# A change to a kernel

A Trainium2 kernel in raw Bass. Each change is traced through the code before it is run; then its result is given, and at the end why.

## The inputs

From the reference program:

~~~python
kernel_name = 'mk_rec_standalone_d1_rec_r8_655b7a'
_drawn_inputs = setup_inputs
def setup_inputs(seed: int=0):
    np.random.seed(seed)
    _w = jnp.asarray
    def _rec_inputs():
        import jax
        import jax.numpy as jnp
        _rk = jax.random.key(seed)
        r_x = jax.random.randint(jax.random.fold_in(_rk, 1), (2048, 24), 0, 1000, jnp.int32)
        return r_x
    r_x = _rec_inputs()
    def _L0_rec_setup():
        import jax, jax.numpy as jnp
        import numpy as np
        FIELD_DIMS = [1000] * 24
        OFFSETS = np.concatenate([[0], np.cumsum(FIELD_DIMS)[:-1]]).astype(np.int64)
        NUM_FIELDS = len(FIELD_DIMS)
        EMBED_DIM = 128
        N_ATT_LAYERS = 3
        N_HEADS = 2
        key = jax.random.key(seed)
        ks = jax.random.split(key, 10)
        B = 2048
        F, E = (NUM_FIELDS, EMBED_DIM)
        D = F * E
        x = jax.random.randint(ks[0], (B, F), 0, 1000, dtype=jnp.int64)
        emb_table = jax.random.normal(ks[1], (sum(FIELD_DIMS), E), jnp.float32) * 0.05
        Wq = jax.random.normal(ks[2], (N_ATT_LAYERS, E, E), jnp.float32) * (1.0 / np.sqrt(E))
        Wk = jax.random.normal(ks[3], (N_ATT_LAYERS, E, E), jnp.float32) * (1.0 / np.sqrt(E))
        Wv = jax.random.normal(ks[4], (N_ATT_LAYERS, E, E), jnp.float32) * (1.0 / np.sqrt(E))
        final_w = jax.random.normal(ks[5], (D, 1), jnp.float32) * 0.0001
        W1 = jax.random.normal(ks[6], (D, 32), jnp.float32) * (1.0 / np.sqrt(D))
        b1 = jnp.zeros((32,), jnp.float32)
        W2 = jax.random.normal(ks[7], (32, 32), jnp.float32) * (1.0 / np.sqrt(32))
        b2 = jnp.zeros((32,), jnp.float32)
        W3 = jax.random.normal(ks[8], (32, 1), jnp.float32) * (1.0 / np.sqrt(32))
        b3 = jnp.zeros((1,), jnp.float32)
        return dict(x=x, emb_table=emb_table, Wq=Wq, Wk=Wk, Wv=Wv, final_w=final_w, W1=W1, b1=b1, W2=W2, b2=b2, W3=W3, b3=b3)
    _L0_rec_all = _L0_rec_setup()
    _L0_rec_in = {k: v for k, v in _L0_rec_all.items() if k in ('emb_table', 'Wq', 'Wk', 'Wv', 'final_w', 'W1', 'b1', 'W2', 'b2', 'W3', 'b3')}
    del _L0_rec_all
    return {'r_x': r_x, 'L0_rec_emb_table': _L0_rec_in['emb_table'], 'L0_rec_Wq': _L0_rec_in['Wq'], 'L0_rec_Wk': _L0_rec_in['Wk'], 'L0_rec_Wv': _L0_rec_in['Wv'], 'L0_rec_final_w': _L0_rec_in['final_w'], 'L0_rec_W1': _L0_rec_in['W1'], 'L0_rec_b1': _L0_rec_in['b1'], 'L0_rec_W2': _L0_rec_in['W2'], 'L0_rec_b2': _L0_rec_in['b2'], 'L0_rec_W3': _L0_rec_in['W3'], 'L0_rec_b3': _L0_rec_in['b3']}
def setup_inputs(seed=0):
    import zlib
    import numpy as np
    out = dict(_drawn_inputs(seed))
    spreads = {'L0_rec_b1': (0.0, 0.8), 'L0_rec_b2': (0.0, 0.8)}
    factors = {'L0_rec_emb_table': 8.0,
     'L0_rec_Wq': 8.0,
     'L0_rec_Wk': 8.0,
     'L0_rec_Wv': 8.0,
     'L0_rec_final_w': 8.0,
     'L0_rec_W1': 8.0,
     'L0_rec_W2': 8.0,
     'L0_rec_W3': 8.0}
    for name, (base, spread) in spreads.items():
        noise = np.random.default_rng([zlib.crc32(name.encode()), seed]).standard_normal(out[name].shape)
        drawn = base * np.exp(spread * noise) if base else spread * noise
        out[name] = jnp.asarray(drawn.astype(out[name].dtype))
    for name, factor in factors.items():
        out[name] = (out[name] * factor).astype(out[name].dtype)
    return out
~~~

## The kernel

This version passes the check below.

~~~python
import concourse.bass as bass
from concourse import mybir
from contextlib import ExitStack
def attention_recommender_kernel(
    nc: bass.Bass,
    x: bass.AP,
    emb_table: bass.AP,
    Wq: bass.AP,
    Wk: bass.AP,
    Wv: bass.AP,
    final_w: bass.AP,
    W1: bass.AP,
    b1: bass.AP,
    W2: bass.AP,
    b2: bass.AP,
    W3: bass.AP,
    b3: bass.AP,
    consts: bass.AP,
    out: bass.AP,
):
    fp32 = mybir.dt.float32
    i32 = mybir.dt.int32
    f32r = mybir.dt.float32r
    ALU = mybir.AluOpType
    ACT = mybir.ActivationFunctionType
    AX = mybir.AxisListType
    B, F = x.shape
    E = emb_table.shape[1]
    L = Wq.shape[0]
    HID = W1.shape[1]
    H = 2
    DH = E // H
    P = 128
    Q = 32
    QB = P // Q
    SB = 16
    T = SB // QB
    NS = 4
    ITB = NS * SB
    NI = B // ITB
    JOBS = L * NS
    LAST = NI - 1
    ROWS = SB * F
    GPS = ROWS // P
    NG = B * F // P
    FULL = JOBS - NS
    PREP = FULL
    DNN0 = 4
    DNN_SLOTS = 3
    FM = F // QB
    CH = 512
    DONE_QUADS = LAST * ITB // QB
    FOLD = 9
    x_rows = x.rearrange("b f -> (b f)").rearrange("(c n p) -> n c p", c=NG // P, p=P)
    w1_v = W1.rearrange("(f e) h -> e f h", f=F)
    fw_v = final_w.rearrange("(f e) o -> f (e o)", f=F)
    ctx = ExitStack()
    with ctx:
        def sb(name, shape, dt=fp32):
            return ctx.enter_context(nc.sbuf_tensor(name, shape, dt))
        def pb(name, shape):
            return ctx.enter_context(nc.psum_tensor(name, shape, fp32))
        def sem(name):
            return ctx.enter_context(nc.semaphore(name))
        cst = sb("cst", [P, P + HID + 3 + QB * Q])
        ident = cst[:, 0:P]
        fold = cst[:, P:P + HID]
        field_base = cst[:, P + HID:P + HID + 3]
        quad_sel = cst[:, P + HID + 3:].rearrange("p (q n) -> p q n", q=QB)
        wq_sb = sb("wq_sb", [P, L, E])
        wk_sb = sb("wk_sb", [P, L, E])
        wv_sb = sb("wv_sb", [P, L, E])
        wqT = sb("wqT", [P, L, E])
        wkT = sb("wkT", [P, L, E])
        mT_high = sb("mT_high", [P, L, H, E], f32r)
        mT_low = sb("mT_low", [P, L, H, E], f32r)
        w1_sb = sb("w1_sb", [P, F, HID])
        fw_rows = sb("fw_rows", [F, E])
        fwT = sb("fwT", [P, F])
        wvT = sb("wvT", [P, E])
        mark_w = sb("mark_w", [P, H, Q])
        b1_sb = sb("b1_sb", [P, 1])
        b2_sb = sb("b2_sb", [P, 1])
        b3_sb = sb("b3_sb", [P, 1])
        w2_blocks = sb("w2_blocks", [P, P])
        w3_col = sb("w3_col", [P, 1])
        w3_blocks = sb("w3_blocks", [P, P])
        ones = sb("ones", [P, Q])
        x_int = sb("x_int", [P, NG // P, P], i32)
        x_f = sb("x_f", [P, NG // P, P])
        ids = sb("ids", [P, NG], i32)
        ids_now = sb("ids_now", [P, NS * GPS], i32)
        rows = sb("rows", [P, NS * GPS, E])
        eT = sb("eT", [P, NS, SB, Q])
        attT = sb("attT", [P, NS, SB, Q])
        high = sb("high", [P, 2, ROWS], f32r)
        low = sb("low", [P, 2, ROWS], f32r)
        keys = sb("keys", [P, H, SB, F])
        values = sb("values", [P, 3, T, E])
        centred = sb("centred", [P, 2, T * H, F])
        probs = sb("probs", [P, 2, T * H, Q])
        probsT = sb("probsT", [P, 2, T * H, Q])
        blocks = sb("blocks", [P, 3, T * H, QB, F])
        marks = sb("marks", [P, 2, T * H, F])
        marked = sb("marked", [P, T * H, F])
        mark_sum = sb("mark_sum", [P, T * H])
        row_max = sb("row_max", [P, T * H])
        row_sum = sb("row_sum", [P, 2, T * H])
        row_inv = sb("row_inv", [P, 2, T * H])
        weighted = sb("weighted", [P, 2, SB, F])
        quad_part = sb("quad_part", [P, DONE_QUADS])
        att_part = sb("att_part", [P, B])
        mark_part = sb("mark_part", [P, B // QB, H])
        h1_part = sb("h1_part", [P, B])
        h1 = sb("h1", [P, CH])
        h2 = sb("h2", [P, CH])
        dnn = sb("dnn", [P, CH])
        logit = sb("logit", [P, CH])
        y = sb("y", [P, CH])
        keys_ps = pb("keys_ps", [P, H, 512])
        values_ps = pb("values_ps", [P, T, E])
        scores_ps = pb("scores_ps", [P, 2, 512])
        out_ps = pb("out_ps", [P, 512])
        turn_ps = pb("turn_ps", [P, 512])
        dnn_ps = pb("dnn_ps", [P, 512])
        loaded = sem("loaded")
        tail_loaded = sem("tail_loaded")
        x_loaded = sem("x_loaded")
        cst_loaded = sem("cst_loaded")
        zeroed = sem("zeroed")
        x_float = sem("x_float")
        x_turned = sem("x_turned")
        ids_ready = sem("ids_ready")
        w_turned = sem("w_turned")
        w_copied = sem("w_copied")
        m_done = sem("m_done")
        m_high = sem("m_high")
        fw_copied = sem("fw_copied")
        m_copied = sem("m_copied")
        ids_copied = sem("ids_copied")
        high_done = sem("high_done")
        low_done = sem("low_done")
        w3_done = sem("w3_done")
        gathered = [sem(f"gathered{s}") for s in range(NS)]
        rows_turned = sem("rows_turned")
        rows_free = sem("rows_free")
        e_copied = sem("e_copied")
        keys_done = sem("keys_done")
        keys_copied = sem("keys_copied")
        values_done = sem("values_done")
        values_copied = sem("values_copied")
        scores_done = sem("scores_done")
        maxed = sem("maxed")
        centred_done = sem("centred_done")
        exp_done = sem("exp_done")
        summed = sem("summed")
        inverted = sem("inverted")
        normed = sem("normed")
        probs_turned = sem("probs_turned")
        blocks_done = sem("blocks_done")
        out_done = sem("out_done")
        att_done = sem("att_done")
        weighted_done = sem("weighted_done")
        marked_done = sem("marked_done")
        mark_summed = sem("mark_summed")
        mark_part_done = sem("mark_part_done")
        part_done = sem("part_done")
        quad_part_done = sem("quad_part_done")
        dnn_done = sem("dnn_done")
        dnn_copied = sem("dnn_copied")
        tail_pe = sem("tail_pe")
        att_summed = sem("att_summed")
        h1_done = sem("h1_done")
        h2_done = sem("h2_done")
        sig_done = sem("sig_done")
        logit_done = sem("logit_done")
        y_done = sem("y_done")
        stored = sem("stored")
        N_ZEROED = 8
        def jobs(i, c):
            return i * JOBS + c + 1
        def full_jobs(i, c):
            return (i + c // JOBS) * FULL + min(c % JOBS + 1, FULL)
        def last_jobs(i, c):
            return (i + c // JOBS) * NS + max(c % JOBS + 1 - FULL, 0)
        def is_full(c):
            return c % JOBS < FULL
        block = ctx.enter_context(nc.Block())
        @block.sync
        def _(sp):
            sp.dma_start(x_int[:], x_rows).then_inc(x_loaded, 16)
            sp.dma_start(cst[:], consts).then_inc(cst_loaded, 16)
            sp.dma_start(wq_sb[:], Wq.rearrange("l e n -> e l n")).then_inc(loaded, 16)
            sp.dma_start(wk_sb[:], Wk.rearrange("l e n -> e l n")).then_inc(loaded, 16)
            sp.dma_start(fw_rows[:], fw_v).then_inc(loaded, 16)
            sp.dma_start(wv_sb[:], Wv.rearrange("l e n -> e l n")).then_inc(loaded, 16)
            sp.dma_start(w1_sb[:], w1_v).then_inc(loaded, 16)
            sp.dma_start(b3_sb[:], b3[None, :].to_broadcast([P, 1])).then_inc(loaded, 16)
            sp.wait_ge(zeroed, N_ZEROED)
            for c in range(P // HID):
                p = slice(c * HID, (c + 1) * HID)
                sp.dma_start(w2_blocks[p, p], W2).then_inc(tail_loaded, 16)
                sp.dma_start(w3_col[p, :], W3).then_inc(tail_loaded, 16)
                sp.dma_start(b1_sb[p, :], b1[:, None]).then_inc(tail_loaded, 16)
                sp.dma_start(b2_sb[p, :], b2[:, None]).then_inc(tail_loaded, 16)
            sp.wait_ge(y_done, 1)
            sp.dma_start(out.rearrange("(c n) o -> c (n o)", n=CH), y[0:P:Q, :]).then_inc(stored, 16)
            sp.wait_ge(stored, 16)
        N_LOADED = 16 * 6
        N_TAIL_LOADED = 16 * 4 * (P // HID)
        @block.gpsimd
        def _(pool):
            def gather_iteration(i, first):
                if not first:
                    pool.wait_ge(gathered[NS - 1], 16 * GPS * i)
                nc.gpsimd.tensor_copy(ids_now[:], ids[:, bass.ds(i * (NS * GPS), NS * GPS)]).then_inc(ids_copied, 1)
                pool.wait_ge(ids_copied, i + 1)
                for s in range(NS):
                    if not first:
                        pool.wait_ge(rows_turned, (i - 1) * NS + s + 1)
                        pool.sem_inc(rows_free, 1)
                    for k in range(GPS):
                        nc.gpsimd.indirect_dma_start(
                            out=rows[:, s * GPS + k, :], out_offset=None, in_=emb_table,
                            in_offset=bass.IndirectOffsetOnAxis(ap=ids_now[:, s * GPS + k:s * GPS + k + 1], axis=0),
                        ).then_inc(gathered[s], 16)
            nc.gpsimd.memset(blocks[:], 0.0).then_inc(zeroed, 1)
            nc.gpsimd.memset(ones[:], 1.0).then_inc(zeroed, 1)
            nc.gpsimd.memset(w2_blocks[:], 0.0).then_inc(zeroed, 1)
            nc.gpsimd.memset(w3_blocks[:], 0.0).then_inc(zeroed, 1)
            pool.wait_ge(ids_ready, 1)
            gather_iteration(0, True)
            pool.wait_ge(ids_ready, NG // P)
            with pool.Fori(1, NI) as i:
                gather_iteration(i, False)
        @block.tensor
        def _(pe):
            def turn_rows(i, s):
                n = i * NS + s
                pe.wait_ge(gathered[s], (i + 1) * (16 * GPS))
                pe.wait_ge(e_copied, n + 1)
                for k in range(GPS):
                    last = nc.tensor.transpose(turn_ps[:, k * P:(k + 1) * P], rows[:, s * GPS + k, :], ident)
                last.then_inc(rows_turned, 1)
            def slot(i, c, first=False, drain=False):
                if not (first and c < 3) and not drain and is_full(c - 3):
                    b = (c - 3) % JOBS
                    pe.wait_ge(blocks_done, full_jobs(i, c - 3))
                    pe.wait_ge(values_copied, jobs(i, c - 3))
                    if not (first and c < 4):
                        pe.wait_ge(att_done, full_jobs(i, c - 4))
                    for t in range(T):
                        for h in range(H):
                            last = nc.tensor.matmul(
                                out_ps[h * DH:(h + 1) * DH, t * QB * F:(t + 1) * QB * F],
                                values[:, b % 3, t, h * DH:(h + 1) * DH],
                                blocks[:, b % 3, t * H + h, :, :], start=True, stop=True)
                    last.then_inc(out_done, 1)
                if not (first and c < 1):
                    b = (c - 1) % JOBS
                    src = eT if b < NS else attT
                    st = b % NS
                    pe.wait_ge(keys_copied, jobs(i, c - 1))
                    if not (first and c < 3):
                        pe.wait_ge(centred_done, jobs(i, c - 3))
                    for m in range(SB):
                        q, t = m % QB, m // QB
                        last = nc.tensor.matmul(
                            scores_ps[q * Q:(q + 1) * Q, b % 2, t * H * F:(t + 1) * H * F].rearrange(
                                "p (h g) -> p h g", h=H),
                            src[:, st, m, :], keys[:, :, m, :], start=True, stop=True)
                    last.then_inc(scores_done, 1)
                if drain:
                    return
                lay, st = c // NS, c % NS
                src = eT if lay == 0 else attT
                pe.wait_ge(low_done, jobs(i, c))
                for h in range(H):
                    passes = ((mT_high, high), (mT_high, low), (mT_low, high))
                    for n, (m_part, in_part) in enumerate(passes):
                        last = nc.tensor.matmul(keys_ps[:, h, 0:ROWS], m_part[:, lay, h, :], in_part[:, c % 2, :],
                                                start=(n == 0), stop=(n == len(passes) - 1))
                    last.then_inc(keys_done, 1)
                if not (first and c < 1):
                    pe.wait_ge(values_copied, jobs(i, c - 1))
                if lay == 0:
                    pe.wait_ge(e_copied, i * NS + st + 2)
                else:
                    pe.wait_ge(att_done, full_jobs(i, c - NS))
                if is_full(c):
                    for t in range(T):
                        last = nc.tensor.matmul(
                            values_ps[:, t, :], src[:, st, t * QB:(t + 1) * QB, :].rearrange("p b f -> p (b f)"),
                            wv_sb[:, lay, :], start=True, stop=True)
                else:
                    for h in range(H):
                        for q in range(QB):
                            last = nc.tensor.matmul(
                                values_ps[q * Q:(q + 1) * Q, :, h * F:(h + 1) * F],
                                mark_w[:, h, :], src[:, st, q:SB:QB, 0:F], start=True, stop=True)
                last.then_inc(values_done, 1)
                if DNN0 <= c < DNN0 + DNN_SLOTS:
                    if c == DNN0 and not first:
                        pe.wait_ge(dnn_copied, i)
                    step = FM // DNN_SLOTS
                    for m in range((c - DNN0) * step, (c - DNN0 + 1) * step):
                        for q in range(QB):
                            f = m * QB + q
                            last = nc.tensor.matmul(
                                dnn_ps[q * Q:(q + 1) * Q, 0:ITB], w1_sb[:, f, :],
                                eT[:, :, :, f], start=(m == 0), stop=(m == FM - 1))
                    if c == DNN0 + DNN_SLOTS - 1:
                        last.then_inc(dnn_done, 1)
            pe.wait_ge(cst_loaded, 16)
            for c in range(NG // P):
                pe.wait_ge(x_float, c + 1)
                if c:
                    pe.wait_ge(ids_ready, c)
                nc.tensor.transpose(turn_ps[:, 0:P], x_f[:, c, :], ident).then_inc(x_turned, 1)
            pe.wait_ge(loaded, N_LOADED)
            for lay in range(L):
                if lay:
                    pe.wait_ge(w_copied, lay)
                nc.tensor.transpose(out_ps[:, 0:P], wq_sb[:, lay, :], ident)
                nc.tensor.transpose(out_ps[:, P:2 * P], wk_sb[:, lay, :], ident).then_inc(w_turned, 1)
                pe.wait_ge(w_copied, lay + 1)
                if lay:
                    pe.wait_ge(m_copied, lay)
                for h in range(H):
                    last = nc.tensor.matmul(keys_ps[:, h, 0:E], wkT[h * DH:(h + 1) * DH, lay, :],
                                            wqT[h * DH:(h + 1) * DH, lay, :], start=True, stop=True)
                last.then_inc(m_done, 1)
            pe.wait_ge(ids_ready, NG // P)
            nc.tensor.transpose(turn_ps[:, 0:F], fw_rows[:, :], ident[0:F, 0:F])
            nc.tensor.transpose(turn_ps[:, P:2 * P], wv_sb[:, L - 1, :], ident).then_inc(m_done, 1)
            pe.wait_ge(m_copied, L)
            pe.wait_ge(fw_copied, 1)
            for h in range(H):
                d = slice(h * DH, (h + 1) * DH)
                last = nc.tensor.matmul(keys_ps[:, h, 0:F], wvT[d, :], fwT[d, :], start=True, stop=True)
            last.then_inc(m_done, 1)
            pe.wait_ge(zeroed, N_ZEROED)
            turn_rows(0, 0)
            for c in range(JOBS):
                slot(0, c, first=True)
                if c < NS - 1:
                    turn_rows(0, c + 1)
                if c >= PREP:
                    turn_rows(1, c - PREP)
            with pe.Fori(1, LAST) as i:
                for c in range(JOBS):
                    slot(i, c)
                    if c >= PREP:
                        turn_rows(i + 1, c - PREP)
            for c in range(JOBS):
                slot(LAST, c)
                if c == FOLD:
                    pe.wait_ge(dnn_copied, NI)
                    pe.wait_ge(e_copied, NI * NS + 1)
                    for n in range(B // CH):
                        last = nc.tensor.matmul(turn_ps[n * Q:(n + 1) * Q, :], fold, h1_part[:, n * CH:(n + 1) * CH],
                                                start=True, stop=True)
                    last.then_inc(tail_pe, 1)
                if c == FOLD + 1:
                    pe.wait_ge(tail_loaded, N_TAIL_LOADED)
                    pe.wait_ge(h1_done, 1)
                    nc.tensor.matmul(dnn_ps[:, :], w2_blocks[:], h1[:], start=True, stop=True).then_inc(tail_pe, 1)
            slot(LAST, JOBS, drain=True)
            pe.wait_ge(w3_done, 1)
            pe.wait_ge(h2_done, 1)
            nc.tensor.matmul(turn_ps[:, :], w3_blocks[:], h2[:], start=True, stop=True).then_inc(tail_pe, 1)
            pe.wait_ge(att_done, full_jobs(LAST, FULL - 1))
            for c in range(B // CH):
                if c == B // CH - 1:
                    pe.wait_ge(part_done, NI * NS)
                nc.tensor.matmul(out_ps[c * Q:(c + 1) * Q, :], ones[:], att_part[:, c * CH:(c + 1) * CH],
                                 start=True, stop=False)
            pe.wait_ge(quad_part_done, 1)
            for q in range(QB):
                for c in range(B // CH):
                    n = min(CH // QB, DONE_QUADS - c * (CH // QB))
                    nc.tensor.matmul(out_ps[c * Q:(c + 1) * Q, q:n * QB:QB], quad_sel[:, q, :],
                                     quad_part[:, c * (CH // QB):c * (CH // QB) + n],
                                     start=False, stop=(q == QB - 1 and c < B // CH - 1))
            pe.wait_ge(mark_part_done, NI * NS)
            for q in range(QB):
                for h in range(H):
                    last = nc.tensor.matmul(out_ps[P - Q:P, CH - ITB + q:CH:QB], quad_sel[:, q, :],
                                            mark_part[:, DONE_QUADS:, h],
                                            start=False, stop=(q == QB - 1 and h == H - 1))
            last.then_inc(att_summed, 1)
        @block.scalar
        def _(act):
            def copy_rows(i, s, first):
                act.wait_ge(rows_turned, i * NS + s + 1)
                if not first:
                    act.wait_ge(dnn_done, i)
                    act.wait_ge(att_done, full_jobs(i - 1, s))
                nc.scalar.copy(eT[:, s, :, 0:F],
                               turn_ps[:, 0:ROWS].rearrange("p (b f) -> p b f", b=SB)).then_inc(e_copied, 1)
            def high_part(i, c, first=False):
                st = c % NS
                if c % JOBS < NS:
                    src = eT
                    act.wait_ge(e_copied, (i + c // JOBS) * NS + st + 2)
                else:
                    src = attT
                    act.wait_ge(att_done, full_jobs(i, c - NS))
                if not (first and c < 2):
                    act.wait_ge(keys_done, jobs(i, c - 2) * H)
                nc.scalar.copy(high[:, c % 2, :].rearrange("p (b f) -> p b f", b=SB),
                               src[:, st, :, 0:F]).then_inc(high_done, 1)
            def slot(i, c, first=False, drain=False, last_it=False):
                if not (first and c < 1):
                    b = (c - 1) % JOBS
                    act.wait_ge(values_done, jobs(i, c - 1))
                    if is_full(c - 1):
                        if not (first and c < 4):
                            act.wait_ge(out_done, full_jobs(i, c - 4))
                        nc.scalar.copy(values[:, b % 3, :, :], values_ps[:, :, :]).then_inc(values_copied, 1)
                    else:
                        if not (first and c - 3 < FULL):
                            act.wait_ge(marked_done, last_jobs(i, c - 3))
                        nc.scalar.copy(marks[:, b % 2, :, :].rearrange("p (t h) g -> p t (h g)", t=T),
                                       values_ps[:, :, 0:H * F]).then_inc(values_copied, 1)
                late = first and c < NS - 1
                early = (c + 1) % JOBS < NS
                next_high = not (drain or late or (c == JOBS - 1 and last_it))
                if next_high and early:
                    high_part(i, c + 1, first)
                if not (first and c < 2) and is_full(c - 2):
                    b = (c - 2) % JOBS
                    act.wait_ge(probs_turned, full_jobs(i, c - 2))
                    if not (first and c < 5):
                        act.wait_ge(out_done, full_jobs(i, c - 5))
                    for q in range(QB):
                        p = slice(q * Q, (q + 1) * Q)
                        last = nc.scalar.copy(blocks[p, b % 3, :, q, :], probsT[p, b % 2, :, 0:F])
                    last.then_inc(blocks_done, 1)
                def exponentials():
                    b = (c - 1) % JOBS
                    act.wait_ge(centred_done, jobs(i, c - 1))
                    if not (first and c < 3):
                        if is_full(c - 3):
                            act.wait_ge(probs_turned, full_jobs(i, c - 3))
                        else:
                            act.wait_ge(mark_summed, last_jobs(i, c - 3))
                    nc.scalar.activation(probs[:, b % 2, :, 0:F], centred[:, b % 2, :, :],
                                         ACT.Exp).then_inc(exp_done, 1)
                behind_output = is_full(c - 2)
                if not (first and c < 1) and (behind_output or drain):
                    exponentials()
                if drain:
                    return
                if next_high and not early:
                    high_part(i, c + 1, first)
                if not (first and c < 1):
                    act.wait_ge(scores_done, jobs(i, c - 1))
                act.wait_ge(keys_done, (jobs(i, c) - 1) * H + 1)
                nc.scalar.copy(keys[:, 0, :, :].rearrange("p b f -> p (b f)"), keys_ps[:, 0, 0:ROWS])
                if not (first and c < 1) and not behind_output:
                    exponentials()
                act.wait_ge(keys_done, jobs(i, c) * H)
                nc.scalar.copy(keys[:, 1, :, :].rearrange("p b f -> p (b f)"), keys_ps[:, 1, 0:ROWS]).then_inc(keys_copied, 1)
                if c == DNN0 + DNN_SLOTS:
                    act.wait_ge(dnn_done, i + 1)
                    nc.scalar.copy(h1_part[:, bass.ds(i * ITB, ITB)], dnn_ps[:, 0:ITB]).then_inc(dnn_copied, 1)
            for lay in range(L):
                act.wait_ge(w_turned, lay + 1)
                nc.scalar.copy(wqT[:, lay, :], out_ps[:, 0:P])
                nc.scalar.copy(wkT[:, lay, :], out_ps[:, P:2 * P]).then_inc(w_copied, 1)
                act.wait_ge(m_done, lay + 1)
                nc.scalar.copy(mT_high[:, lay, :, :], keys_ps[:, :, 0:E]).then_inc(m_high, 1)
            act.wait_ge(m_done, L + 1)
            nc.scalar.copy(fwT[:], turn_ps[:, 0:F]).then_inc(e_copied, 1)
            nc.scalar.copy(wvT[:], turn_ps[:, P:2 * P]).then_inc(fw_copied, 1)
            act.wait_ge(m_done, L + 2)
            nc.scalar.copy(mark_w[:, :, 0:F], keys_ps[:, :, 0:F]).then_inc(m_high, 1)
            act.wait_ge(zeroed, N_ZEROED)
            copy_rows(0, 0, True)
            high_part(0, 0, first=True)
            for c in range(JOBS):
                slot(0, c, first=True)
                if c < NS - 1:
                    copy_rows(0, c + 1, True)
                    high_part(0, c + 1, first=True)
                if c >= PREP:
                    copy_rows(1, c - PREP, False)
            with act.Fori(1, LAST) as i:
                for c in range(JOBS):
                    slot(i, c)
                    if c >= PREP:
                        copy_rows(i + 1, c - PREP, False)
            for c in range(JOBS):
                slot(LAST, c, last_it=True)
                if c == FOLD:
                    act.wait_ge(tail_pe, 1)
                    nc.scalar.activation(h1[:], turn_ps[:, :], ACT.Relu, bias=b1_sb[:]).then_inc(h1_done, 1)
                if c == FOLD + 1:
                    act.wait_ge(tail_pe, 2)
                    nc.scalar.activation(h2[:], dnn_ps[:, :], ACT.Relu, bias=b2_sb[:]).then_inc(h2_done, 1)
            slot(LAST, JOBS, drain=True)
            act.wait_ge(tail_pe, 3)
            nc.scalar.activation(dnn[:], turn_ps[:, :], ACT.Sigmoid, bias=b3_sb[:]).then_inc(sig_done, 1)
            act.wait_ge(logit_done, 1)
            nc.scalar.activation(y[:], logit[:], ACT.Sigmoid).then_inc(y_done, 1)
        @block.vector
        def _(dve):
            def weigh_product(i, s):
                dve.wait_ge(att_done, full_jobs(i, FULL - NS + s))
                nc.vector.tensor_tensor(weighted[:, s % 2, :, :], attT[:, s, :, 0:F],
                                        fwT[:].unsqueeze(1).to_broadcast([P, SB, F]),
                                        ALU.mult).then_inc(weighted_done, 1)
            def weigh_sum(i, s):
                dve.wait_ge(weighted_done, i * NS + s + 1)
                nc.vector.reduce_sum(att_part[:, bass.ds(i * ITB + s * SB, SB)], weighted[:, s % 2, :, :],
                                     axis=AX.X).then_inc(part_done, 1)
            weighings = {8: [(weigh_product, 0, 0)], 9: [(weigh_sum, 0, 0), (weigh_product, 0, 1)], 3: [(weigh_sum, 1, 1)],
                         4: [(weigh_product, 1, 2)], 5: [(weigh_product, 1, 3), (weigh_sum, 1, 2)],
                         6: [(weigh_sum, 1, 3)]}
            last_weighings = {10: [(weigh_sum, 1), (weigh_product, 2)], 11: [(weigh_sum, 2), (weigh_product, 3)]}
            def low_part(i, c):
                src = eT if c % JOBS < NS else attT
                dve.wait_ge(high_done, jobs(i, c))
                nc.vector.tensor_tensor(low[:, c % 2, :].rearrange("p (b f) -> p b f", b=SB), src[:, c % NS, :, 0:F],
                                        high[:, c % 2, :].rearrange("p (b f) -> p b f", b=SB),
                                        ALU.subtract).then_inc(low_done, 1)
            def exponential_sums(i, c, b):
                dve.wait_ge(exp_done, jobs(i, c - 1))
                nc.vector.reduce_sum(row_sum[:, b, :], probs[:, b, :, 0:F], axis=AX.X).then_inc(summed, 1)
            def norm(i, c, b):
                dve.wait_ge(summed, jobs(i, c - 1))
                nc.vector.reciprocal(row_inv[:, b, :], row_sum[:, b, :]).then_inc(inverted, 1)
                dve.wait_ge(inverted, jobs(i, c - 1))
                nc.vector.tensor_tensor(probs[:, b, :, 0:F], probs[:, b, :, 0:F],
                                        row_inv[:, b, :].unsqueeze(2).to_broadcast([P, T * H, F]),
                                        ALU.mult).then_inc(normed, 1)
            def turn_probs(i, c, first):
                dve.wait_ge(normed, full_jobs(i, c))
                if not (first and c < 2):
                    dve.wait_ge(blocks_done, full_jobs(i, c - 2))
                nc.vector.transpose(probsT[:, c % 2, :, :].rearrange("p a g -> p (a g)"),
                                    probs[:, c % 2, :, :].rearrange("p a g -> p (a g)")).then_inc(probs_turned, 1)
            def slot(i, c, first=False, drain=False, last_it=False):
                softmax = not (first and c < 1)
                b = (c - 1) % 2
                sc = scores_ps[:, b, 0:T * H * F].rearrange("p (a g) -> p a g", g=F)
                marking = not (first and c < 2) and not is_full(c - 2)
                b2 = (c - 2) % 2
                early = (c + 1) % JOBS < NS and not (first and c < NS) and not (last_it and c == JOBS - 1)
                if not (first and c < 3) and is_full(c - 2) and c != 2:
                    turn_probs(i, c - 2, first)
                if not drain and (c >= NS or first):
                    low_part(i, c)
                if not (first and c < 3) and is_full(c - 3) and not drain:
                    lay, st = (c - 3) % JOBS // NS, (c - 3) % NS
                    dve.wait_ge(out_done, full_jobs(i, c - 3))
                    nc.vector.tensor_tensor(attT[:, st, :, 0:F],
                                            out_ps[:, 0:ROWS].rearrange("p (b f) -> p b f", b=SB),
                                            (eT if lay == 0 else attT)[:, st, :, 0:F], ALU.add).then_inc(att_done, 1)
                if drain:
                    weigh_sum(i, NS - 1)
                if softmax:
                    dve.wait_ge(scores_done, jobs(i, c - 1))
                    nc.vector.reduce_max(row_max[:], sc, axis=AX.X).then_inc(maxed, 1)
                if marking:
                    dve.wait_ge(exp_done, jobs(i, c - 2))
                    nc.vector.reduce_sum(row_sum[:, b2, :], probs[:, b2, :, 0:F], axis=AX.X).then_inc(summed, 1)
                if softmax:
                    dve.wait_ge(maxed, jobs(i, c - 1))
                    if not (first and c < 3):
                        dve.wait_ge(exp_done, jobs(i, c - 3))
                    nc.vector.tensor_tensor(centred[:, b, :, :], sc,
                                            row_max[:].unsqueeze(2).to_broadcast([P, T * H, F]),
                                            ALU.subtract).then_inc(centred_done, 1)
                if not drain and early:
                    low_part(i, c + 1)
                if marking and softmax and is_full(c - 1):
                    exponential_sums(i, c, b)
                if marking:
                    n = last_jobs(i, c - 2)
                    dve.wait_ge(values_copied, jobs(i, c - 2))
                    nc.vector.tensor_tensor(marked[:], probs[:, b2, :, 0:F], marks[:, b2, :, :],
                                            ALU.mult).then_inc(marked_done, 1)
                    dve.wait_ge(summed, jobs(i, c - 2))
                    nc.vector.reciprocal(row_inv[:, b2, :], row_sum[:, b2, :]).then_inc(inverted, 1)
                    if softmax and is_full(c - 1):
                        norm(i, c, b)
                    dve.wait_ge(marked_done, n)
                    nc.vector.reduce_sum(mark_sum[:], marked[:], axis=AX.X).then_inc(mark_summed, 1)
                if last_it and c == FOLD:
                    dve.wait_ge(mark_part_done, LAST * NS)
                    nc.vector.tensor_tensor(quad_part[:], mark_part[:, 0:DONE_QUADS, 0], mark_part[:, 0:DONE_QUADS, 1],
                                            ALU.add).then_inc(quad_part_done, 1)
                if last_it:
                    for step, s in last_weighings.get(c, []):
                        step(i, s)
                if not drain:
                    for step, back, s in weighings.get(c, []):
                        if not (first and back):
                            step(i - back, s)
                if c == 1 and marking:
                    turn_probs(i, 0, first)
                if marking:
                    dve.wait_ge(mark_summed, n)
                    dve.wait_ge(inverted, jobs(i, c - 2))
                    nc.vector.tensor_tensor(mark_part[:, bass.ds((n - 1) * T, T), :].rearrange("p t h -> p (t h)"),
                                            mark_sum[:], row_inv[:, b2, :], ALU.mult).then_inc(mark_part_done, 1)
                if softmax and is_full(c - 1) and not marking:
                    exponential_sums(i, c, b)
                    norm(i, c, b)
                    if c == 1:
                        turn_probs(i, 0, first)
            def last_marks():
                n, b = NI * NS, (JOBS - 1) % 2
                dve.wait_ge(exp_done, NI * JOBS)
                nc.vector.reduce_sum(row_sum[:, b, :], probs[:, b, :, 0:F], axis=AX.X).then_inc(summed, 1)
                dve.wait_ge(values_copied, NI * JOBS)
                nc.vector.tensor_tensor(marked[:], probs[:, b, :, 0:F], marks[:, b, :, :], ALU.mult).then_inc(marked_done, 1)
                dve.wait_ge(summed, NI * JOBS)
                nc.vector.reciprocal(row_inv[:, b, :], row_sum[:, b, :]).then_inc(inverted, 1)
                dve.wait_ge(marked_done, n)
                nc.vector.reduce_sum(mark_sum[:], marked[:], axis=AX.X).then_inc(mark_summed, 1)
                dve.wait_ge(mark_summed, n)
                dve.wait_ge(inverted, NI * JOBS)
                nc.vector.tensor_tensor(mark_part[:, (n - 1) * T:n * T, :].rearrange("p t h -> p (t h)"),
                                        mark_sum[:], row_inv[:, b, :], ALU.mult).then_inc(mark_part_done, 1)
            dve.wait_ge(x_loaded, 16)
            for c in range(NG // P):
                nc.vector.tensor_copy(x_f[:, c, :], x_int[:, c, :]).then_inc(x_float, 1)
            dve.wait_ge(cst_loaded, 16)
            for c in range(NG // P):
                dve.wait_ge(x_turned, c + 1)
                for r in range(3):
                    first_col = (r - c * P) % 3
                    last = nc.vector.tensor_scalar(ids[:, c * P + first_col:(c + 1) * P:3],
                                                   turn_ps[:, first_col:P:3],
                                                   field_base[:, r:r + 1], None, ALU.add)
                last.then_inc(ids_ready, 1)
            nc.vector.memset(eT[:, :, :, F:Q], 0.0).then_inc(zeroed, 1)
            nc.vector.memset(attT[:, :, :, F:Q], 0.0).then_inc(zeroed, 1)
            nc.vector.memset(probs[:, :, :, F:Q], 0.0).then_inc(zeroed, 1)
            nc.vector.memset(mark_w[:, :, F:Q], 0.0).then_inc(zeroed, 1)
            dve.wait_ge(zeroed, N_ZEROED)
            for lay in range(L):
                dve.wait_ge(m_high, lay + 1)
                nc.vector.tensor_tensor(mT_low[:, lay, :, :], keys_ps[:, :, 0:E], mT_high[:, lay, :, :],
                                        ALU.subtract).then_inc(m_copied, 1)
            dve.wait_ge(m_high, L + 1)
            for c in range(JOBS):
                slot(0, c, first=True)
            dve.wait_ge(tail_loaded, N_TAIL_LOADED)
            for c in range(P // HID):
                p = slice(c * HID, (c + 1) * HID)
                last = nc.vector.tensor_copy(w3_blocks[p, p], w3_col[p, :].to_broadcast([HID, HID]))
            last.then_inc(w3_done, 1)
            with dve.Fori(1, LAST) as i:
                for c in range(JOBS):
                    slot(i, c)
            for c in range(JOBS + 1):
                slot(LAST, c, drain=(c >= JOBS), last_it=True)
            last_marks()
            dve.wait_ge(att_summed, 1)
            dve.wait_ge(sig_done, 1)
            nc.vector.tensor_tensor(logit[:], out_ps[:, :], dnn[:], ALU.add).then_inc(logit_done, 1)
_INS = ['r_x', 'L0_rec_emb_table', 'L0_rec_Wq', 'L0_rec_Wk', 'L0_rec_Wv', 'L0_rec_final_w', 'L0_rec_W1',
        'L0_rec_b1', 'L0_rec_W2', 'L0_rec_b2', 'L0_rec_W3', 'L0_rec_b3']
def _constants(np):
    P, HID, F, DIM = 128, 32, 24, 1000
    ident = np.eye(P, dtype=np.float32)
    fold = np.tile(np.eye(HID, dtype=np.float32), (P // HID, 1))
    p = np.arange(P)
    base = np.stack([((P * n + p) % F) * DIM for n in range(3)], axis=1).astype(np.float32)
    quads = np.repeat(np.repeat(np.eye(P // HID, dtype=np.float32), HID, axis=0), HID, axis=1)
    return np.ascontiguousarray(np.concatenate([ident, fold, base, quads], axis=1))
def kernel(**inputs):
    import numpy as _np
    import concourse.bacc as _bacc
    from concourse import mybir as _mybir
    from concourse.bass_utils import run_bass_kernel_spmd as _run
    nc = _bacc.Bacc("TRN2", target_bir_lowering=False, num_devices=1)
    arrays, args = {}, []
    for name in _INS:
        a = _np.ascontiguousarray(inputs[name])
        arrays[f"in_{name}_dram"] = a
        args.append(nc.dram_tensor(f"in_{name}_dram", a.shape, _mybir.dt.from_np(a.dtype), kind="ExternalInput").ap())
    consts = _constants(_np)
    arrays["consts_dram"] = consts
    args.append(nc.dram_tensor("consts_dram", consts.shape, _mybir.dt.float32, kind="ExternalInput").ap())
    args.append(nc.dram_tensor("out_0_dram", (2048, 1), _mybir.dt.float32, kind="ExternalOutput").ap())
    attention_recommender_kernel(nc, *args)
    r = _run(nc, [arrays], core_ids=[0])
    return r.results[0]["out_0_dram"]
~~~

## The check

Each version is built for the chip and then run in the instruction-level simulator with its race detector on. The run must end, and the outputs must be finite and agree with the reference within bounds. A version can fail by a data race, a semaphore race, a deadlock, NaN or inf, wrong values, a read of memory that it has not written, or a refusal by the build. The simulator fills memory that was never written with NaN and refuses most reads of bytes that still belong to an earlier tile.

## Change 1, to the kernel above

~~~diff
--- before.py
+++ after.py
@@ -132,10 +132,11 @@
         x_turned = sem("x_turned")
         ids_ready = sem("ids_ready")
         w_turned = sem("w_turned")
+        fw_turned = sem("fw_turned")
         w_copied = sem("w_copied")
+        m_half = sem("m_half")
         m_done = sem("m_done")
         m_high = sem("m_high")
-        fw_copied = sem("fw_copied")
         m_copied = sem("m_copied")
         ids_copied = sem("ids_copied")
         high_done = sem("high_done")
@@ -177,6 +178,10 @@
         y_done = sem("y_done")
         stored = sem("stored")
         N_ZEROED = 8
+        w_ps = [out_ps, dnn_ps, scores_ps[:, 0, :]]
+        m_ps = [keys_ps[:, :, 0:E], scores_ps[:, 1, 0:H * E].rearrange("p (h e) -> p h e", h=H),
+                out_ps[:, 0:H * E].rearrange("p (h e) -> p h e", h=H)]
+        mark_ps = dnn_ps[:, 0:H * F].rearrange("p (h f) -> p h f", h=H)
         def jobs(i, c):
             return i * JOBS + c + 1
         def full_jobs(i, c):
@@ -281,6 +286,8 @@
                         last = nc.tensor.matmul(keys_ps[:, h, 0:ROWS], m_part[:, lay, h, :], in_part[:, c % 2, :],
                                                 start=(n == 0), stop=(n == len(passes) - 1))
                     last.then_inc(keys_done, 1)
+                if first and c < NS - 1:
+                    turn_rows(0, c + 1)
                 if not (first and c < 1):
                     pe.wait_ge(values_copied, jobs(i, c - 1))
                 if lay == 0:
@@ -319,32 +326,41 @@
                 nc.tensor.transpose(turn_ps[:, 0:P], x_f[:, c, :], ident).then_inc(x_turned, 1)
             pe.wait_ge(loaded, N_LOADED)
             for lay in range(L):
-                if lay:
-                    pe.wait_ge(w_copied, lay)
-                nc.tensor.transpose(out_ps[:, 0:P], wq_sb[:, lay, :], ident)
-                nc.tensor.transpose(out_ps[:, P:2 * P], wk_sb[:, lay, :], ident).then_inc(w_turned, 1)
+                nc.tensor.transpose(w_ps[lay][:, 0:P], wq_sb[:, lay, :], ident)
+                nc.tensor.transpose(w_ps[lay][:, P:2 * P], wk_sb[:, lay, :], ident).then_inc(w_turned, 1)
+            def make_m(lay):
                 pe.wait_ge(w_copied, lay + 1)
-                if lay:
-                    pe.wait_ge(m_copied, lay)
                 for h in range(H):
-                    last = nc.tensor.matmul(keys_ps[:, h, 0:E], wkT[h * DH:(h + 1) * DH, lay, :],
+                    if lay and h:
+                        pe.wait_ge(m_half, lay)
+                    last = nc.tensor.matmul(m_ps[lay][:, h, :], wkT[h * DH:(h + 1) * DH, lay, :],
                                             wqT[h * DH:(h + 1) * DH, lay, :], start=True, stop=True)
+                    if lay and not h:
+                        last.then_inc(m_half, 1)
                 last.then_inc(m_done, 1)
+            make_m(0)
             pe.wait_ge(ids_ready, NG // P)
             nc.tensor.transpose(turn_ps[:, 0:F], fw_rows[:, :], ident[0:F, 0:F])
-            nc.tensor.transpose(turn_ps[:, P:2 * P], wv_sb[:, L - 1, :], ident).then_inc(m_done, 1)
-            pe.wait_ge(m_copied, L)
-            pe.wait_ge(fw_copied, 1)
+            nc.tensor.transpose(turn_ps[:, P:2 * P], wv_sb[:, L - 1, :], ident).then_inc(fw_turned, 1)
+            make_m(1)
+            turn_rows(0, 0)
+            make_m(2)
+            pe.wait_ge(e_copied, 1)
             for h in range(H):
                 d = slice(h * DH, (h + 1) * DH)
-                last = nc.tensor.matmul(keys_ps[:, h, 0:F], wvT[d, :], fwT[d, :], start=True, stop=True)
+                if h:
+                    pe.wait_ge(m_half, L)
+                last = nc.tensor.matmul(mark_ps[:, h, :], wvT[d, :], fwT[d, :], start=True, stop=True)
+                if not h:
+                    last.then_inc(m_half, 1)
             last.then_inc(m_done, 1)
             pe.wait_ge(zeroed, N_ZEROED)
-            turn_rows(0, 0)
+            pe.wait_ge(m_copied, 1)
             for c in range(JOBS):
+                if c == 1:
+                    pe.wait_ge(m_copied, L)
+                    pe.wait_ge(m_high, L + 1)
                 slot(0, c, first=True)
-                if c < NS - 1:
-                    turn_rows(0, c + 1)
                 if c >= PREP:
                     turn_rows(1, c - PREP)
             with pe.Fori(1, LAST) as i:
@@ -467,18 +483,22 @@
                     nc.scalar.copy(h1_part[:, bass.ds(i * ITB, ITB)], dnn_ps[:, 0:ITB]).then_inc(dnn_copied, 1)
             for lay in range(L):
                 act.wait_ge(w_turned, lay + 1)
-                nc.scalar.copy(wqT[:, lay, :], out_ps[:, 0:P])
-                nc.scalar.copy(wkT[:, lay, :], out_ps[:, P:2 * P]).then_inc(w_copied, 1)
+                nc.scalar.copy(wqT[:, lay, :], w_ps[lay][:, 0:P])
+                nc.scalar.copy(wkT[:, lay, :], w_ps[lay][:, P:2 * P]).then_inc(w_copied, 1)
+            def high_m(lay):
                 act.wait_ge(m_done, lay + 1)
-                nc.scalar.copy(mT_high[:, lay, :, :], keys_ps[:, :, 0:E]).then_inc(m_high, 1)
-            act.wait_ge(m_done, L + 1)
-            nc.scalar.copy(fwT[:], turn_ps[:, 0:F]).then_inc(e_copied, 1)
-            nc.scalar.copy(wvT[:], turn_ps[:, P:2 * P]).then_inc(fw_copied, 1)
-            act.wait_ge(m_done, L + 2)
-            nc.scalar.copy(mark_w[:, :, 0:F], keys_ps[:, :, 0:F]).then_inc(m_high, 1)
+                nc.scalar.copy(mT_high[:, lay, :, :], m_ps[lay]).then_inc(m_high, 1)
+            high_m(0)
+            act.wait_ge(fw_turned, 1)
+            nc.scalar.copy(fwT[:], turn_ps[:, 0:F])
+            nc.scalar.copy(wvT[:], turn_ps[:, P:2 * P]).then_inc(e_copied, 1)
             act.wait_ge(zeroed, N_ZEROED)
             copy_rows(0, 0, True)
             high_part(0, 0, first=True)
+            high_m(1)
+            high_m(2)
+            act.wait_ge(m_done, L + 1)
+            nc.scalar.copy(mark_w[:, :, 0:F], mark_ps).then_inc(m_high, 1)
             for c in range(JOBS):
                 slot(0, c, first=True)
                 if c < NS - 1:
@@ -642,12 +662,16 @@
             nc.vector.memset(probs[:, :, :, F:Q], 0.0).then_inc(zeroed, 1)
             nc.vector.memset(mark_w[:, :, F:Q], 0.0).then_inc(zeroed, 1)
             dve.wait_ge(zeroed, N_ZEROED)
-            for lay in range(L):
+            def low_m(lay):
                 dve.wait_ge(m_high, lay + 1)
-                nc.vector.tensor_tensor(mT_low[:, lay, :, :], keys_ps[:, :, 0:E], mT_high[:, lay, :, :],
+                nc.vector.tensor_tensor(mT_low[:, lay, :, :], m_ps[lay], mT_high[:, lay, :, :],
                                         ALU.subtract).then_inc(m_copied, 1)
+            low_m(0)
+            slot(0, 0, first=True)
+            low_m(1)
+            low_m(2)
             dve.wait_ge(m_high, L + 1)
-            for c in range(JOBS):
+            for c in range(1, JOBS):
                 slot(0, c, first=True)
             dve.wait_ge(tail_loaded, N_TAIL_LOADED)
             for c in range(P // HID):
~~~

### Trace

1. Hunks in order.
 - Semaphores: `fw_turned` and `m_half` are added, `fw_copied` is removed.
 - Views: `w_ps` (out_ps, dnn_ps, scores bank 0), `m_ps` (the two keys banks, scores bank 1, out_ps) and `mark_ps` (dnn_ps).
 - Tensor `slot`: `turn_rows(0, c + 1)` moves between keys and values.
 - Tensor setup: the three layers' weight transposes without waits, `make_m`, an earlier `turn_rows(0, 0)`, marks into dnn_ps, new waits at c=0 and c=1.
 - Scalar setup: copies regrouped; `e_copied` moves to the `wvT` copy; `high_m(1)`, `high_m(2)` and the mark copy follow `high_part(0, 0)`.
 - Vector setup: `low_m(0)`, `slot(0, 0)`, `low_m(1)`, `low_m(2)`, then slots from 1.

2. Shapes and banks. PSUM holds keys 2, values 1, scores 2, out 1, turn 1 and dnn 1, eight 2 KiB banks as before. `m_ps[1]` and `m_ps[2]` cover 256 fp32 columns, 1 KiB of one bank. `mark_ps` covers 48 columns. `m_ps[lay][:, h, :]` is 128 columns. In `low_m` only `m_ps[lay]` is in PSUM; `mT_high` is SBUF, so the Vector instruction has one PSUM input. All operands are legal.

3. Do the unwaited transposes overwrite anything live? Layers 0, 1, 2 write three different banks, each for the first time. Scalar copies them in order, giving `w_copied` 1, 2, 3. `make_m(lay)` waits for `lay + 1`, so `wqT` and `wkT` are complete. While Scalar reads scores bank 0 for layer 2, `make_m(1)` may write scores bank 1; the Trainium skill's PSUM page puts collisions per bank and quadrant, and these are two banks.

4. Reuse of those banks in setup. `make_m(2)` writes out_ps, last read by Scalar for layer 0: `w_copied` >= 3 covers it. Marks write dnn_ps, last read for layer 1: `make_m(1)` already waited for `w_copied` >= 2. Both close.

5. Two row tiles into one bank. `wkT[h * DH:(h + 1) * DH, ...]` uses rows 0-63 and 64-127. The PSUM page says different row tiles may not write one bank at once. Layer 0 writes two keys banks. Layer 1: h=0 raises `m_half` to 1, and h=1 waits for `m_half` >= 1. Layer 2 raises it to 2 and waits for 2. Marks raise it to 3 and wait for `L` = 3. Only this queue increments it, and each next increment follows the previous wait, so no other increment can satisfy one. The second `start=True` clears bits but no data, and nothing later accumulates on h=0. Serialized.

6. Counts of `m_done` and `m_high`. `make_m` gives `m_done` 1, 2, 3 and marks give 4; the wv transpose now raises `fw_turned`. Scalar waits for 1, 2, 3 and `L + 1` = 4. `m_high` ends at 4, as Vector's `m_high, L + 1` expects. `fw_copied` has no remaining user in the listing.

7. Turn bank at the start. PE waits for `ids_ready` 3 before the fw and wv transposes, so Vector's id reads are done. Scalar waits for `fw_turned`, copies `fwT`, then `wvT` with `e_copied` to 1. Scalar's queue is strict FIFO on the PSUM page, and the increment rides the second copy. `turn_rows(0, 0)` waits for `e_copied` >= 1 and `gathered[0]` >= 48 before writing columns 0-383. Marks wait for `e_copied` >= 1 before reading `fwT` and `wvT`. The total stays 1 + row copies, so the later `+ 2` offsets and the `NI * NS + 1` wait keep their meaning.

8. Can setup deadlock? PE before slot 0 needs `w_copied` 3, `e_copied` 1, gathers, `zeroed` 8 and `m_copied` 1. Pool gathers need its memsets and `ids_ready`. Scalar reaches `e_copied` 1 after `high_m(0)` and `fw_turned`, both earlier on PE. Vector issues its four memsets before `low_m(0)`, and needs `zeroed` 8 and `m_high` 1 for it. Scalar then needs `rows_turned` 1, issued by PE before `make_m(2)`, and afterwards `m_done` 2, 3, 4, all preceding PE slot 0. No cycle.

9. Slot 0. PE wants `low_done` 1. Vector's `slot(0, 0)` runs `low_part` after `high_done` 1; `softmax`, `marking` and `early` are false and `weighings` has no key 0. Scalar's `high_part(0, 0)` waits for `e_copied` 2, from `copy_rows(0, 0)`. PE writes the keys banks only after `m_copied` >= 1, after both `high_m(0)` and `low_m(0)` read them. Layer 0 alone is used here. Closed.

10. Moved `turn_rows`. In slot 0, after keys, n=1: wait for `e_copied` >= 2, already implied by `low_done` 1; `rows_turned` becomes 2. Values then want `e_copied` >= 2. Scalar's slot 0 needs `keys_done` 1 and 2, then `copy_rows(0, 1)` makes `e_copied` 3. In slot 1, n=2 wants 3, implied by `low_done` 2; Scalar's slot 1 needs `values_done` 1, `scores_done` 1, `centred_done` 1 and `keys_done` 4, none behind the moved transposes' consumer. In slot 2, n=3 wants 4 and copy 3 makes 5. At c=8, `turn_rows(1, 0)` wants 5. No extra turn occurs in the loop or last iteration since `first` is false there.

11. First slot-loop writes to borrowed banks. Scores bank 0 is written at c=1 for b=0; Scalar's `w_ps[2]` reads ended by `w_copied` 3. Scores bank 1 is written at c=2; `m_copied` >= 3 at c=1 covers `high_m(1)` and `low_m(1)`. out_ps is written at c=3, covered by the same wait for `low_m(2)`. dnn_ps is written at c=4; is the mark copy done? PE waited for `m_high` >= 4 at c=1. That wait also covers `mark_w` at c=8 and layers 1 and 2 of `mT_high`; `m_copied` 3 covers `mT_low`.

12. Progress at c=1. Scalar issues both `high_m` calls and the mark copy before its slot 0, and Vector runs `low_m(1)`, `low_m(2)` before its slot 1. Their producers precede PE slot 0. The waits are met. `mark_w` columns F:Q are zeroed before Scalar's copy to 0:F, and Vector's first `fwT` read is at c=8, after `m_high` 4.

13. Forecast: no fault found. The riskiest access is the scores write into bank 1 at c=2, which had held layer 1's product; `pe.wait_ge(m_copied, L)` at c=1 closes it. The row-tile pairs in one bank are closed by `m_half`. The version should pass.

Verdict before the run: it passes the check (chance of passing: 92 in 100).

### Result

The version passed the check.

## Why change 1 passed

A near version failed with a data race:

~~~text
PsumBankConflict: PSUM bank conflict (core 0): PE WRITE(scores_ps) and the earlier PE WRITE(scores_ps) both use PSUM bank 4, partitions 0-31, and nothing orders them: the earlier instruction is PE instruction #14 and engine PE is only synchronized with PE instructions through #7. PSUM collision: two Tensor Engine matmuls from different row tiles (stationary operands at SBUF partitions 0 and 64, tiling mode 64x128) write the same PSUM bank quadrant (partitions 0-127 and 0-127) without ordering. The PE array runs different row tiles of one tiling mode concurrently; on trn2 this is NRT error 1004 (PSUM_COLLISION) at 4 or more fp32 columns per matmul and silently wrong sums at 1-2 columns.
[cut]
~~~

From that version to this one:

~~~diff
--- before.py
+++ after.py
@@ -135,4 +135,5 @@
         fw_turned = sem("fw_turned")
         w_copied = sem("w_copied")
+        m_half = sem("m_half")
         m_done = sem("m_done")
         m_high = sem("m_high")
@@ -331,6 +332,10 @@
                 pe.wait_ge(w_copied, lay + 1)
                 for h in range(H):
+                    if lay and h:
+                        pe.wait_ge(m_half, lay)
                     last = nc.tensor.matmul(m_ps[lay][:, h, :], wkT[h * DH:(h + 1) * DH, lay, :],
                                             wqT[h * DH:(h + 1) * DH, lay, :], start=True, stop=True)
+                    if lay and not h:
+                        last.then_inc(m_half, 1)
                 last.then_inc(m_done, 1)
             make_m(0)
@@ -344,5 +349,9 @@
             for h in range(H):
                 d = slice(h * DH, (h + 1) * DH)
+                if h:
+                    pe.wait_ge(m_half, L)
                 last = nc.tensor.matmul(mark_ps[:, h, :], wvT[d, :], fwT[d, :], start=True, stop=True)
+                if not h:
+                    last.then_inc(m_half, 1)
             last.then_inc(m_done, 1)
             pe.wait_ge(zeroed, N_ZEROED)
~~~

The easiest place to break was the move of layer 1's and layer 2's products, and of the marks product, into one bank each. `m_ps[1]` puts both heads in `scores_ps[:, 1, 0:H * E]`, `m_ps[2]` both in `out_ps`, and `mark_ps` both in `dnn_ps`. The two heads take their stationary operands from partitions 0-63 and 64-127 (`wkT[h * DH:(h + 1) * DH, ...]`, `wvT[d, :]`), so they are different row tiles. The PSUM skill page states the rule: different row tiles may not write one bank at the same time, and software must order them.

`pe.wait_ge(m_half, lay)` before h=1, met only by the h=0 matmul's own `last.then_inc(m_half, 1)`, orders each pair; the marks pair waits for `L`.

The near version lacks exactly these lines. Its message names two `scores_ps` writes in bank 4 with stationary operands "at SBUF partitions 0 and 64", and nothing ordering them: the layer 1 pair, the only setup product in `scores_ps`. The out_ps and dnn_ps pairs have the same shape; their failure is not run.

Layer 0 needs no such wait, since `keys_ps[:, :, 0:E]` gives each head its own bank. The old code put every one of these pairs in `keys_ps`, which protected them.

On a chip. No chip run of this version is shown, and a pass in the simulator leaves that open.

The trace in hindsight. The forecast was right. Step 5 decided it: it found the row-tile pairs in layers 1, 2 and the marks, and counted `m_half` as 1, 2, 3 against waits of 1, 2 and `L` = 3, which the code confirms. Step 13 ranked the scores write at c=2 as riskiest and put the row-tile pairs second; the near version's run shows the pair wait to be a line that the check does need. The pass settles, for the checker, the doubts of steps 8 and 12 about setup deadlock and of step 11 about the borrowed banks.

To carry over. When a change moves matmuls of one tiling mode with stationary operands at different start partitions from separate PSUM banks into one bank quadrant, check that a wait on a completion semaphore or an explicit drain orders each pair, because TensorE queue order alone does not.
